# A change to a kernel

A Trainium2 kernel in raw Bass. Each change is traced through the code before it is run; then its result is given, and at the end why.

## The inputs

From the reference program:

~~~python
kernel_name = 'mk_adaln_attn_ffn_d1_seqx_r8_e214e0'
~~~

The reference program's inputs, by name, type and shape:

~~~text
x: float32 [8, 128, 512]
itok_B_0_7: int32 [8]
itok_B_0_23: int32 [8]
L0_cond_W: float32 [512, 512]
L0_cond_Wr: float32 [8, 512]
L0_cond_A: float32 [8, 16, 512]
L0_cond_B: float32 [8, 512, 16]
L0_attn_up_w: float32 [128, 512]
L0_attn_gate_w: float32 [128, 512]
L0_attn_local_point: float32 [128]
L0_attn_local_approx_output: float32 [512, 128]
L0_attn_fuse_weight: float32 [512, 128, 6]
L0_attn_discount_factor: float32 [6]
L0_attn_ffn_gate_w: float32 [1248, 512]
L0_attn_ffn_up_w: float32 [1248, 512]
L0_attn_ffn_down_w: float32 [512, 1248]
L0_cond2_W: float32 [512, 512]
L0_cond2_b: float32 [512]
L0_cond2_lora_As: float32 [32, 512, 16]
L0_cond2_lora_Bs: float32 [32, 16, 512]
L0_ffn_w1: float32 [1376, 512]
L0_ffn_w3: float32 [1376, 512]
L0_ffn_w2: float32 [512, 1376]
L0_ffn_lora_A1: float32 [16, 512]
L0_ffn_lora_B1: float32 [1376, 16]
L0_ffn_lora_A3: float32 [16, 512]
L0_ffn_lora_B3: float32 [1376, 16]
L0_ffn_lora_A2: float32 [16, 1376]
L0_ffn_lora_B2: float32 [512, 16]
~~~

## The kernel

This version passes the check below. Parts that the changes do not touch are left out, as marked.

~~~python
from contextlib import ExitStack
import concourse.bass as bass
from concourse import mybir
ALU = mybir.AluOpType
ACT = mybir.ActivationFunctionType
AX = mybir.AxisListType
F32 = mybir.dt.float32
F32R = mybir.dt.float32r
I32 = mybir.dt.int32
BF16 = mybir.dt.bfloat16
P = 128
BATCH, SEQ, D = 8, 128, 512
# ... lines 13 to 16 left out
KC = D // P
EXPERTS, RANK = 8, 16
# ... lines 19 to 32 left out
P_FFN = P_AP + 1 + ORDERS
PHASES = (((0, 5), (5, 5)), ((0, 6), (6, 5)))
CLASSIC = (0, 2)
RING = 4
WARM = 39
KS = 96
LO_A = slice(64, 96)
LO_B = slice(32, 64)
SU_LOADS = 6
S2_B = 3 * D
KB = TILES * RANK
TOP, BOTTOM = slice(0, KB), slice(KB, 2 * KB)
S_WR = 0
S_LP = S_WR + KC * EXPERTS
S_B2 = S_LP + 1
S_DISC = S_B2 + KC
S_REV = S_DISC + ORDERS
S_IOTA = S_REV + EXPERTS
S_MASK = S_IOTA + EXPERTS
S_ID = S_MASK + TILES
S_COLS = S_ID + P
FIRST = ([("x", 0, 0), ("w", 0, 0)] + [("x", 0, c) for c in range(1, KC)]
         + [("w", 0, 1), ("x", 1, 0), ("x", 1, 1), ("w", 0, 2), ("x", 1, 2), ("x", 1, 3), ("w", 0, 3)])
OUTPUTS = ([(0, c, slice(0, N), KC + c) for c in range(KC)] + [(1, c, slice(0, N), c) for c in range(KC - 1)]
           + [(1, KC - 1, slice(0, N // 2), KC - 1), (1, KC - 1, slice(N // 2, N), KC)])
SLOT = [p % RING for p in range(P_FFN)]
P_CHUNK, P_HALF, P_FULL = ([], []), [], []
for _s in range(2):
    for _ph, (_c0, _n) in enumerate(PHASES[_s]):
        for _i in range(_n):
            P_CHUNK[_s].append(len(SLOT))
# ... lines 64 to 70 stand in the diff
    if _s == 0:
        P_S13 = len(SLOT)
        P_S2 = P_S13 + 1
        P_W2 = P_S2 + 4
        SLOT += [3, 0, 1, 2, 3, 0, 1, 2, 3]
PIECES = len(SLOT)
PLANE = 7 * 256
PART1 = (slice(0, 256), slice(1536, 1792))
PART2 = (slice(256, 1792), slice(0, 1536))
RAW1 = (slice(0, 256), slice(2816, 3072))
RAW2 = (slice(512, 2048), slice(1024, 2560))
RAWS = {"A11": (0, 2816), "A21": (256, 2560), "A12": (512, 2304), "A22": (768, 2048)}
SUMS = {"S1": 1024, "S2": 1280, "S3": 1536, "S4": 1792}
OPERAND = {"A11": (0, 1536), "A12": (256, 1280), "A22": (512, 1024),
           "S1": (768, 0), "S2": (1024, 256), "S3": (1280, 512), "S4": (1536, 768)}
B11, B21, B22, T1, T2, T3, T4 = range(7)
B12 = T4
BANK_A, BANK_B, BANK_C, BANK_E = (2, 4), (3, 5), 1, 0
PASS = ((0, 2, 3, 1), (0, 4, 5, 1))
def x_count(h, c):
    return KC * h + c + 1
def place(s, c):
    for ph, (c0, n) in enumerate(PHASES[s]):
        if c0 <= c < c0 + n:
            return ph, c - c0, n
def build(nc, x, ids_b, slot_ids, small, pieces, lora_a, lora_b, stk_up, out):
    with ExitStack() as ctx:
        def sb(name, shape, dt=F32):
            return ctx.enter_context(nc.sbuf_tensor(name, shape, dt))
        def sem(name):
            return ctx.enter_context(nc.semaphore(name))
# ... lines 102 to 108 stand in the diff
        HF2 = [nc.alloc_sbuf_tensor_at(f"HF2{g}", [P, 2, N], F32, offset=G_AT + g * SLOT_BYTES) for g in (5, 7, 9, 11)]
        X = sb("X", [P, HALVES, KC, N])
        WU = sb("WU", [P, 2, 2, PLANE], F32R)
        DW = sb("DW", [P, 2, 2, N], F32R)
        raw = sb("raw", [P, 6, N])
        T = sb("T", [P, 8, N])
        ga_raw = sb("ga_raw", [P, BATCH * KC * RANK])
        sm = sb("sm", [P, S_COLS])
        idb = sb("idb", [P, BATCH], I32)
        idf = sb("idf", [P, BATCH])
        slot_i = sb("slot_i", [1, BATCH], I32)
        slot_f = sb("slot_f", [1, 3, BATCH])
        slot_ok = sb("slot_ok", [1, BATCH], I32)
        WR = sb("WR", [P, KC, 2, EXPERTS], F32R)
        warm = sb("warm", [P, P], BF16)
        unused = sb("unused", [P, 1])
        coef = sb("coef", [P, ORDERS])
        lang = sb("lang", [P, BATCH, EXPERTS])
        S13 = sb("S13", [KS, D], F32R)
        S2 = sb("S2", [KS, 4 * D], F32R)
        SU = sb("SU", [KS, 4 * P], F32R)
        su_raw = sb("su_raw", [KS, 4 * P])
        lg = sb("lg", [P, BATCH, EXPERTS])
        lg2 = sb("lg2", [P, BATCH, EXPERTS])
        eq = sb("eq", [P, 2, BATCH, EXPERTS])
        one1 = sb("one1", [P, BATCH, EXPERTS])
        one2 = sb("one2", [P, BATCH, EXPERTS])
        col = sb("col", [P, 8, BATCH])
        PS = ctx.enter_context(nc.psum_tensor("PS", [P, 8, N], F32))
        PB = [PS[:, i, :] for i in range(8)]
        raw_flat = raw[:].rearrange("p a n -> p (a n)")
        wu_flat = WU[:].rearrange("p a b n -> p (a b n)")
        def wu_at(k):
            return wu_flat[:, k:k + 2 * N].rearrange("p (b n) -> p b n", b=2)
        XS = [[HT[:, T2 + k // 2, k % 2] for k in range(KC)], [G[:, KC + k] for k in range(KC)]]
        CW = [G[:, k] for k in range(KC)]
        CA, CB, UPW, GATEW = G[:, 8], G[:, 9], DW[:, 0], DW[:, 1]
        GATED = [G[:, 10], G[:, 11]]
        APW = [wu_at(2 * N * m) for m in range(ORDERS + 1)]
        TERM = [[G[:, 2 * m + h] if m < ORDERS else DW[:, h] for m in range(ORDERS + 1)] for h in range(HALVES)]
        H = [[HT[:, (B11, B21)[c // 2], c % 2] for c in range(KC)], [HT[:, (B12, B22)[c // 2], c % 2] for c in range(KC)]]
        XS2 = [[HT[:, T1 + k // 2, k % 2] for k in range(KC)], [HT[:, T3, 0], HT[:, T3, 1], G[:, 10], G[:, 11]]]
        W2 = [G[:, 2 * k] for k in range(KC)]
        A2S = G[:, 8]
        B2S = DW
        MASKED = [wu_at(0), wu_at(2 * N)]
        gb_raw = T[:, 6:8, :]
        LT = T[0:2 * EXPERTS, 6:8, :]
        HFQ = [{B11: HF[:, 0, 0:2], B21: HF[:, 0, 2:4], B12: HF[:, 1, 0:2], B22: HF[:, 1, 2:4]},
               {B11: HF2[0][:], B21: HF2[1][:], B12: HF2[2][:], B22: HF2[3][:]}]
        LOGITS, LOWB, GATEST = (0, 2), (1, 6), (2, 0)
        LOGITST = LOGITS[0]
        BASE1 = ((3, 7, 4, 5), (0, 1, 2, 3))
        UPB, GATEB = (4, 6), (5, 7)
        APB = ((0, 1, 2, 3), (4, 5, 6, 7))
# ... lines 164 to 169 stand in the diff
        ids_in = sem("ids_in")
        slots_in = sem("slots_in")
        raw_in = [sem(f"raw_in{s}") for s in range(RING)]
        lora_a_in, lora_b_in = sem("lora_a_in"), sem("lora_b_in")
        su_in = sem("su_in")
        out_done = sem("out_done")
        warm_ready = sem("warm_ready")
        logits_t_done = sem("logits_t_done")
        logits_done = sem("logits_done")
        low_done = sem("low_done")
        gates_t_done = sem("gates_t_done")
        base_done = sem("base_done")
        upgate_done = sem("upgate_done")
        order_done = sem("order_done")
        approx_done = sem("approx_done")
        p1_done, p2_done, p3_done, p4_done = sem("p1_done"), sem("p2_done"), sem("p3_done"), sem("p4_done")
        p5_done, p6_done, p7_done = sem("p5_done"), sem("p6_done"), sem("p7_done")
        classic_done = sem("classic_done")
        half_read = sem("half_read")
        pass_done = sem("pass_done")
        down1_done, down2_done = sem("down1_done"), sem("down2_done")
        merge_done = sem("merge_done")
        hi_first = sem("hi_first")
        stacked_low = sem("stacked_low")
        hi_w = sem("hi_w")
        hi_x = sem("hi_x")
        hi_wr = sem("hi_wr")
        hi_low = sem("hi_low")
        hi_base = sem("hi_base")
# ... lines 199 to 201 left out
        silu = [sem("silu0"), sem("silu1")]
        copied_ab, copied_bc, copied_e = sem("copied_ab"), sem("copied_bc"), sem("copied_e")
# ... lines 204 to 219 left out
        base_ready = sem("base_ready")
# ... lines 221 to 238 left out
        merged = sem("merged")
# ... lines 240 to 243 left out
        def raw_slot(p):
            k = (0, 1, 4, 5)[SLOT[p]]
            return raw[:, k, :]
        def raw_count(p):
            return 16 * SLOT[:p + 1].count(SLOT[p])
        def before_in_slot(p):
            return max(q for q in range(p) if SLOT[q] == SLOT[p])
# ... lines 251 to 259 left out
        def fast(s, c):
            return c if s == 0 else C1 + c - CLASSIC[1]
        def unit(s, c):
            return C1 * s + c
        def merge_of(c):
            return c if c < 6 else 12 + (c - 6)
        MERGE_HALF, MERGE_FULL = 6, 17
        def par(s, c):
            return place(s, c)[1] % 2
        def wu_set(s, c):
            return (par(s, c) + s) % 2
        def wu_prior(s, c):
            ph, i, _ = place(s, c)
            return c - 2 if i >= 2 or place(s, c - 1)[1] % 2 == 1 else (c - 1 if i == 0 else c - 3)
        def g_pair(s, c, part):
            i = place(s, c)[1]
            return G[:, 2 * i:2 * i + 2, part, :]
        def g_of(s, c, h):
            return G[:, 2 * place(s, c)[1] + h]
        def full_w(s, j):
            return DW[:, j] if j < 2 else wu_at(2 * PLANE * (1 - s) + 2 * N * (j - 2))
        block = ctx.enter_context(nc.Block())
        @block.sync
        def _(sp):
            for kind, h, c in FIRST:
                if kind == "x":
                    sp.dma_start(X[:, h, c, :], x[h, c]).then_inc(x_in[h][c], 16)
                else:
                    sp.dma_start(raw_slot(P_CW + c), pieces[P_CW + c]).then_inc(raw_in[SLOT[P_CW + c]], 16)
            for p in range(RING, PIECES):
                sp.wait_ge(w_ready, before_in_slot(p) + 1)
                sp.dma_start(raw_slot(p), pieces[p]).then_inc(raw_in[SLOT[p]], 16)
            for n, (h, c, cols, _) in enumerate(OUTPUTS):
                sp.wait_ge(out_ready, n + 1)
                sp.dma_start(out[h, c, :, cols], X[:, h, c, cols]).then_inc(out_done, 16)
            sp.wait_ge(out_done, 16 * len(OUTPUTS))
        @block.gpsimd
        def _(pool):
# ... lines 298 to 308 stand in the diff
                for row in (b % TILES * RANK, KB + b % TILES * RANK):
                    pool.dma_start(gb_raw[row:row + RANK, b // TILES, :], lora_b[s]).then_inc(lora_b_in, 16)
            for q in range(1, SU_LOADS):
                pool.wait_ge(su_ready, q)
                pool.dma_start(su_raw[:], stk_up[q]).then_inc(su_in, 16)
        @block.scalar
        def _(act):
            def copy(o, i):
                return nc.scalar.activation(o, i, ACT.Copy)
            def x_hi(h, c):
                act.wait_ge(x_in[h][c], 16)
                copy(XS[h][c][:, 0, :], X[:, h, c, :]).then_inc(hi_x, 1)
            def w_hi(p, dst):
                act.wait_ge(raw_in[SLOT[p]], raw_count(p))
                copy(dst[:, 0, :], raw_slot(p)).then_inc(hi_w, 1)
            def gate_low(h):
                act.wait_ge(low_mul, h + 1)
                copy(GATED[h][:, 0, :], T[:, 2 + h, :]).then_inc(hi_low, 1)
            def base_hi(h, c):
                act.wait_ge(base_done, KC * h + c + 1)
                hi = copy(H[h][c][:, 0, :], PB[BASE1[h][c]][:])
                if h == 0:
                    hi = copy(HF[:, 0, c, :], PB[BASE1[h][c]][:])
                hi.then_inc(hi_base, 1)
            act.wait_ge(warm_ready, 1)
            nc.scalar.activation(unused[:], warm[:, 0:1], ACT.Exp)
            for kind, h, c in FIRST:
                if kind == "x":
                    x_hi(h, c)
# ... lines 338 to 363 left out
            for m in range(ORDERS + 1):
                p = P_AP + m
                act.wait_ge(raw_in[SLOT[p]], raw_count(p))
# ... lines 367 to 390 left out
            def part1_hi(s, c, free, n):
                act.wait_ge(free, n)
                p = P_CHUNK[s][c]
                if s == 0:
                    act.wait_ge(raw_in[SLOT[p]], raw_count(p))
                else:
                    act.wait_ge(merged, merge_of(c) + 1)
                k = par(s, c)
                copy(WU[:, wu_set(s, c), 0, PART1[k]], raw_flat[:, RAW1[k]]).then_inc(hi_w, 1)
            def part2_hi(s, c, free, n):
                act.wait_ge(free, n)
                act.wait_ge(sums_done, fast(s, c) + 1)
                k = par(s, c)
                copy(WU[:, wu_set(s, c), 0, PART2[k]], raw_flat[:, RAW2[k]]).then_inc(hi_w, 1)
            def half_hi(s, q):
# ... lines 406 to 408 left out
                if s == 0:
                    act.wait_ge(raw_in[SLOT[p]], raw_count(p))
                else:
                    act.wait_ge(merged, MERGE_HALF + q + 1)
                copy(DW[:, q % 2, 0, :], raw_slot(p)).then_inc(hi_w, 1)
            def full_hi(s, j):
                if j == 0:
                    act.wait_ge(half_read, (5, 11)[s])
                if j == 2:
                    act.wait_ge(p4_done, fast(s, (8, 9)[s]) + 1)
                p = P_FULL[s] + j
                if s == 0:
                    act.wait_ge(raw_in[SLOT[p]], raw_count(p))
                else:
                    act.wait_ge(merged, MERGE_FULL + j + 1)
                copy(full_w(s, j)[:, 0, :], raw_slot(p)).then_inc(hi_w, 1)
            def copy_ab(s, c, free, n):
                k = par(s, c)
                act.wait_ge(free, n)
                act.wait_ge(p1_done, fast(s, c) + 1)
                copy(PB[BANK_B[k]], PB[BANK_A[k]]).then_inc(copied_ab, 1)
            def copy_bc(s, c, free, n):
                act.wait_ge(free, n)
                act.wait_ge(p6_done, fast(s, c) + 1)
                copy(PB[BANK_C], PB[BANK_B[par(s, c)]]).then_inc(copied_bc, 1)
            def copy_e(s, c):
                if fast(s, c):
                    act.wait_ge(added_d, fast(s, c))
                act.wait_ge(p5_done, fast(s, c) + 1)
                copy(T[:, 4, :], PB[BANK_E]).then_inc(copied_e, 1)
            def silu_of(s, c, h, done, n, bank):
                act.wait_ge(done, n)
                if unit(s, c):
                    act.wait_ge(g_mul[h], unit(s, c))
                nc.scalar.activation(T[:, h, :], PB[bank], ACT.Silu).then_inc(silu[h], 1)
            def fast_silu(s, c, h):
                k = par(s, c)
                silu_of(s, c, h, (p2_done, p3_done)[h], fast(s, c) + 1, (BANK_A, BANK_B)[h][k])
            def g_hi(s, c):
                for h in range(HALVES):
                    act.wait_ge(g_mul[h], unit(s, c) + 1)
                copy(g_pair(s, c, 0), T[:, 2:4, :]).then_inc(hi_g, 1)
            def steady(s, c):
                part1_hi(s, c + 1, p4_done, fast(s, wu_prior(s, c + 1)) + 1)
                copy_bc(s, c, g_mul[0], unit(s, c))
                g_hi(s, c - 1)
                copy_e(s, c)
                part2_hi(s, c + 1, p4_done, fast(s, wu_prior(s, c + 1)) + 1)
                fast_silu(s, c, 0)
                copy_ab(s, c + 1, silu[1], unit(s, c - 1) + 1)
                fast_silu(s, c, 1)
            def su_hi(q):
                act.wait_ge(su_in, 16 * (q + 1))
                if q:
                    act.wait_ge(merge_done, merge_of(2 * q - 1) + 1)
                copy(SU[:], su_raw[:]).then_inc(hi_su, 1)
# ... lines 465 to 517 left out
            act.wait_ge(raw_in[SLOT[P_S13]], raw_count(P_S13))
            copy(S13[:], raw_slot(P_S13)[0:KS]).then_inc(hi_w, 1)
            for k in range(4):
                act.wait_ge(raw_in[SLOT[P_S2 + k]], raw_count(P_S2 + k))
                copy(S2[:, k * D:(k + 1) * D], raw_slot(P_S2 + k)[0:KS]).then_inc(hi_w, 1)
# ... lines 523 to 558 left out
            act.wait_ge(merged, 1)
# ... lines 560 to 567 left out
            act.wait_ge(merged, 2)
# ... lines 569 to 577 left out
            copy_ab(1, 2, g_mul[1], unit(1, 0) + 1)
# ... lines 579 to 584 left out
            copy_bc(1, 2, g_mul[1], unit(1, 1) + 1)
# ... lines 586 to 588 left out
            copy_ab(1, 3, g_mul[0], unit(1, 1) + 1)
# ... lines 590 to 595 left out
            copy_bc(1, 5, g_mul[0], unit(1, 5))
# ... lines 597 to 604 left out
            part1_hi(1, 6, p4_done, fast(1, 4) + 1)
            part2_hi(1, 6, p4_done, fast(1, 4) + 1)
            copy_ab(1, 6, pass_added, 8 + 3)
            su_hi(4)
            part1_hi(1, 7, p4_done, fast(1, 5) + 1)
            copy_bc(1, 6, pass_added, 8 + 8)
            copy_e(1, 6)
            part2_hi(1, 7, p4_done, fast(1, 5) + 1)
# ... lines 613 to 620 left out
            copy_bc(1, 10, g_mul[0], unit(1, 10))
# ... lines 622 to 631 left out
        def _(dve):
# ... lines 633 to 686 left out
            def base_lo(h, c):
                dve.wait_ge(hi_base, KC * h + c + 1)
                lo(H[h][c][:, 1, :], PB[BASE1[h][c]][:], H[h][c][:, 0, :]).then_inc(base_ready, 1)
# ... lines 690 to 774 left out
            def sums(s, c):
                p = P_CHUNK[s][c]
                if s == 0:
                    for k in range(2):
                        dve.wait_ge(raw_in[SLOT[p + k]], raw_count(p + k))
                else:
                    dve.wait_ge(merged, merge_of(c) + 1)
                if fast(s, c):
# ... lines 783 to 788 left out
                V.tensor_tensor(sum_at("S2"), sum_at("S1"), raws(s, c, "A11"), ALU.subtract).then_inc(dve_step, 1)
                dve.wait_ge(dve_step, n + 3)
                V.tensor_tensor(sum_at("S4"), raws(s, c, "A12"), sum_at("S2"), ALU.subtract).then_inc(sums_done, 1)
# ... lines 792 to 802 left out
            def full_lo(s, j):
                w_lo(P_FULL[s] + j, full_w(s, j))
            def add_b(s, c):
                bank = PB[BANK_B[par(s, c)]]
                dve.wait_ge(copied_bc, fast(s, c) + 1)
                dve.wait_ge(copied_e, fast(s, c) + 1)
                V.tensor_tensor(bank, bank, T[:, 4, :], ALU.add).then_inc(added_b, 1)
            def add_d(s, c):
                dve.wait_ge(p7_done, fast(s, c) + 1)
                V.tensor_tensor(T[:, 5, :], PB[BANK_C], T[:, 4, :], ALU.add).then_inc(added_d, 1)
            def mul0(s, c):
                dve.wait_ge(p4_done, fast(s, c) + 1)
                dve.wait_ge(silu[0], unit(s, c) + 1)
                V.tensor_tensor(T[:, 2, :], PB[BANK_C], T[:, 0, :], ALU.mult).then_inc(g_mul[0], 1)
            def mul1(s, c):
                dve.wait_ge(added_d, fast(s, c) + 1)
                dve.wait_ge(silu[1], unit(s, c) + 1)
                V.tensor_tensor(T[:, 3, :], T[:, 5, :], T[:, 1, :], ALU.mult).then_inc(g_mul[1], 1)
            def g_lo(s, c):
                dve.wait_ge(hi_g, unit(s, c) + 1)
                lo(g_pair(s, c, 1), T[:, 2:4, :], g_pair(s, c, 0)).then_inc(g_ready, 1)
            def steady(s, c):
                mul0(s, c - 1)
                if s and c % 2 == 0:
                    su_lo(c // 2 + 1)
                sums(s, c + 1)
                part1_lo(s, c + 1)
                g_lo(s, c - 1)
                add_b(s, c)
                add_d(s, c)
                part2_lo(s, c + 1)
            def pass_add(s, ph):
                for n, bank in enumerate(PASS[ph]):
                    o, h = 2 * ph + n // 2, n % 2
                    dve.wait_ge(pass_done, 8 * s + 4 * ph + n + 1)
                    V.tensor_tensor(X[:, h, o, :], PB[bank], X[:, h, o, :], ALU.add).then_inc(pass_added, 1)
            def su_lo(q):
                dve.wait_ge(hi_su, q + 1)
                V.tensor_tensor(SU[LO_B], su_raw[LO_B], f32(SU[LO_B]), ALU.subtract).then_inc(su_ready, 1)
            def merge_chunk(c):
                p = P_CHUNK[1][c]
                for k in range(2):
                    dve.wait_ge(raw_in[SLOT[p + k]], raw_count(p + k))
                dve.wait_ge(merge_done, merge_of(c) + 1)
                at = 0 if par(1, c) == 0 else 2048
                dst = raw_flat[:, at:at + 2 * N]
                update = PS[:, 6:8, :].rearrange("p b n -> p (b n)")
                V.scalar_tensor_tensor(dst, update, SCALING, dst, ALU.mult, ALU.add).then_inc(merged, 1)
            def merge_piece(p, n, bank):
                dve.wait_ge(raw_in[SLOT[p]], raw_count(p))
                dve.wait_ge(merge_done, n + 1)
                V.scalar_tensor_tensor(raw_slot(p), PB[bank], SCALING, raw_slot(p), ALU.mult, ALU.add).then_inc(merged, 1)
# ... lines 855 to 861 stand in the diff
            steps[0] += 2
            q1 = HFQ[0]
            dve.wait_ge(dve_step, steps[0])
            t_add(q1[B11], q1[B12], q1[B11])
            t_add(T[:, 6:8, :], q1[B22], q1[B12])
            dve.wait_ge(t_made, 1)
            t_add(q1[B22], q1[B22], q1[B11])
            dve.wait_ge(t_made, 3)
            t_add(q1[B21], q1[B21], q1[B22])
            t_lo(T1, q1[B11], 1)
            dve.wait_ge(t_made, 4)
            t_lo(T4, q1[B21], 2)
            t_lo(T2, q1[B22], 3)
            t_lo(T3, T[:, 6:8, :], 4)
            sums(0, 0)
            part1_lo(0, 0)
            part2_lo(0, 0)
            for h in range(HALVES):
                for c in range(KC):
                    dve.wait_ge(approx_done, KC * h + c + 1)
                    V.tensor_tensor(X[:, h, c, :], PB[APB[h][c]][:], X[:, h, c, :], ALU.add).then_inc(res_added, 1)
            sums(0, 1)
            part1_lo(0, 1)
            add_b(0, 0)
            add_d(0, 0)
            part2_lo(0, 1)
            mul1(0, 0)
            for c in range(1, 4):
                steady(0, c)
# ... lines 891 to 893 left out
            g_lo(0, 3)
            add_b(0, 4)
            add_d(0, 4)
# ... lines 897 to 899 left out
            g_lo(0, 4)
# ... lines 901 to 910 left out
            add_b(0, 5)
            add_d(0, 5)
# ... lines 913 to 919 left out
            g_lo(0, 8)
            add_b(0, 9)
            full_lo(0, 1)
            add_d(0, 9)
# ... lines 924 to 926 left out
            g_lo(0, 9)
# ... lines 928 to 931 left out
            for k in range(4):
                dve.wait_ge(hi_w, P_S2 + k + 1)
                rows, cols = LO_A if k < 3 else LO_B, slice(k * D, (k + 1) * D)
                V.tensor_tensor(S2[rows, cols], raw_slot(P_S2 + k)[rows], f32(S2[rows, cols]), ALU.subtract).then_inc(w_ready, 1)
# ... lines 936 to 961 left out
            def base2_lo(h, c):
                dve.wait_ge(hi_base, KC * (HALVES + h) + c + 1)
                lo(H[h][c][:, 1, :], q2[((B11, B21), (B12, B22))[h][c // 2]][:, c % 2, :], H[h][c][:, 0, :]).then_inc(base_ready, 1)
# ... lines 965 to 970 left out
            def classic_mul(c, h):
                dve.wait_ge(classic_done, 4 * c + 2 * h + 2)
                dve.wait_ge(silu[h], unit(1, c) + 1)
# ... lines 974 to 983 left out
            dve.wait_ge(base_ready, 4 * KC)
# ... lines 985 to 1000 left out
            g_lo(1, 0)
# ... lines 1002 to 1007 left out
            classic_mul(1, 1)
            dve.wait_ge(t_made, 8)
            t_lo(T4, q2[B21], 8)
            g_lo(1, 1)
            su_lo(2)
            sums(1, 3)
            part1_lo(1, 3)
            add_b(1, 2)
            add_d(1, 2)
            part2_lo(1, 3)
            merge_chunk(4)
            mul1(1, 2)
            for c in range(3, 5):
                steady(1, c)
                if c == 3:
                    merge_chunk(5)
                else:
                    merge_half(0)
                mul1(1, c)
            mul0(1, 4)
            half_lo(1, 0)
            g_lo(1, 4)
            add_b(1, 5)
            merge_half(1)
            add_d(1, 5)
            half_lo(1, 1)
            mul1(1, 5)
            mul0(1, 5)
            g_lo(1, 5)
            merge_half(2)
# ... lines 1038 to 1045 stand in the diff
            merge_chunk(6)
            sums(1, 6)
            part1_lo(1, 6)
            part2_lo(1, 6)
            merge_chunk(7)
            pass_add(1, 1)
            su_lo(4)
            sums(1, 7)
            part1_lo(1, 7)
            add_b(1, 6)
            add_d(1, 6)
            part2_lo(1, 7)
            merge_chunk(8)
            mul1(1, 6)
            for c in range(7, 10):
                steady(1, c)
                if c < 9:
# ... lines 1063 to 1079 stand in the diff
            g_lo(1, 10)
            merge_full(4)
            full_lo(1, 4)
            for n, (h, c, cols, bank) in enumerate(OUTPUTS):
                dve.wait_ge(down2_done, n + 1)
                V.tensor_tensor(X[:, h, c, cols], PB[bank][:, cols], X[:, h, c, cols], ALU.add).then_inc(out_ready, 1)
        @block.tensor
        def _(pe):
            def product(o, w, xx, cols, start, stop):
                pe.matmul(o, w[:, 1, cols], xx[:, 0, :], start=start, stop=False)
                pe.matmul(o, w[:, 0, cols], xx[:, 1, :], start=False, stop=False)
                return pe.matmul(o, w[:, 0, cols], xx[:, 0, :], start=False, stop=stop)
            def chunk(k):
                return slice(k * P, (k + 1) * P)
            def logits(h, k):
                bank, xk = PB[LOGITS[h]], XS[h][k]
                if k:
                    pe.matmul(bank[0:EXPERTS, :], WR[:, k, 0, :], xk[:, 1, :], start=False, stop=False,
                              skip_group_check=True)
                mm = pe.matmul(bank[0:2 * EXPERTS, :], WR[:, k, :, :].rearrange("p a e -> p (a e)"), xk[:, 0, :],
                               start=(k == 0), stop=(k == KC - 1))
                if k == 0:
                    pe.matmul(bank[0:EXPERTS, :], WR[:, k, 0, :], xk[:, 1, :], start=False, stop=False,
                              skip_group_check=True)
                if k == KC - 1:
                    mm.then_inc(logits_t_done, 1)
            def transpose_logits():
                for h in range(HALVES):
                    pe.wait_ge(logits_copied, HALVES)
                    for t in range(TILES):
                        a = (TILES * h + t) * 2 * EXPERTS
                        mm = pe.transpose(PB[LOGITST][:, a:a + 2 * EXPERTS], LT[:, h, chunk(t)],
                                          sm[0:2 * EXPERTS, S_ID:S_ID + 2 * EXPERTS])
                mm.then_inc(logits_done, 1)
            def low_rank(h, w, bank, ready, count, between=None):
                for k in range(KC):
# ... lines 1116 to 1118 left out
                    mm = product(PB[bank][:], w, XS[h][k], chunk(k), k == 0, k == KC - 1)
                mm.then_inc(low_done, 1)
            def base(xs, banks, ws, p0, frees, between=None):
                for k in range(KC):
# ... lines 1123 to 1125 left out
                    for o in range(KC):
                        if k == 0 and frees[o] is not None:
                            pe.wait_ge(*frees[o])
                        product(PB[banks[o]][:], ws[k], xs[k], chunk(o), k == 0, False)
            def add_low(h, banks, w, low, n):
                pe.wait_ge(low_ready, n)
                for o in range(KC):
                    product(PB[banks[o]][:], w, low, chunk(o), False, True).then_inc(base_done, 1)
            def transpose_gates(h):
                pe.wait_ge(gates_done, h + 1)
                for t in range(TILES):
                    mm = pe.transpose(PB[GATEST[h]][:, chunk(t)], T[:, 4 + h, chunk(t)], sm[:, S_ID:S_ID + P])
# ... lines 1138 to 1141 left out
            def base_0(k, between=None):
                pe.wait_ge(x_ready, x_count(0, k))
                pe.wait_ge(*((w_ready, P_CW + k + 1) if k else (first_ready, 1)))
                for o in range(KC):
# ... lines 1146 to 1149 left out
                    product(PB[BASE1[0][o]], CW[k], XS[0][k], chunk(o), k == 0, False)
# ... lines 1151 to 1170 left out
            base(XS[1], BASE1[1], CW, P_CW, [(gates_copied, 2), (low_mul, 1), (gates_copied, 1), (base_ready, 1)])
            frees = {0: (base_ready, 3), 1: (base_ready, 4), 2: (low_mul, 2), 3: (base_ready, 2)}
            for h in range(HALVES):
                for k in range(2):
                    pe.wait_ge(w_ready, (P_UP, P_GATE)[k] + 1)
                    pe.wait_ge(*frees[2 * h + k])
                    for c in range(KC):
                        pe.wait_ge(base_ready, KC * h + c + 1)
                        mm = product(PB[(UPB, GATEB)[k][h]][:], (UPW, GATEW)[k], H[h][c], chunk(c), c == 0, c == KC - 1)
# ... lines 1180 to 1182 left out
            for m, h in [(0, 0), (1, 0), (0, 1), (1, 1)] + [(m, h) for m in range(2, ORDERS + 1) for h in range(HALVES)]:
                pe.wait_ge(w_ready, P_AP + m + 1)
                pe.wait_ge(term_ready, split_count(h, m))
                for o in range(KC):
                    if m == 0 and h == 0:
                        pe.wait_ge(base_ready, KC + o + 1)
# ... lines 1189 to 1191 left out
                    mm = product(PB[APB[h][o]][:], APW[m], TERM[h][m], chunk(o), m == 0, m == ORDERS)
# ... lines 1193 to 1198 left out
            def fast_product(s, c, weight, moving, bank, start):
                w, at = WU[:, wu_set(s, c)], OPERAND[weight][par(s, c)]
                for kc in range(2):
                    cols, xx = slice(at + kc * P, at + (kc + 1) * P), HT[:, moving, kc]
                    pe.matmul(bank, w[:, 1, cols], xx[:, 0, :], start=start and kc == 0, stop=False, skip_group_check=not start)
                    pe.matmul(bank, w[:, 0, cols], xx[:, 1, :], start=False, stop=False, skip_group_check=not start)
                    mm = pe.matmul(bank, w[:, 0, cols], xx[:, 0, :], start=False, stop=kc == 1, skip_group_check=not start)
# ... lines 1206 to 1210 left out
            def p5(s, c, free, n, t=0):
# ... lines 1212 to 1215 left out
                fast_product(s, c, "S1", T1, PB[BANK_E], True).then_inc(p5_done, 1)
            def p6(s, c, t=0):
                piece_ready(s, c, 1)
                pe.wait_ge(copied_ab, fast(s, c) + 1)
                if t:
                    pe.wait_ge(t_ready, t)
                fast_product(s, c, "S2", T2, PB[BANK_B[par(s, c)]], False).then_inc(p6_done, 1)
            def p2(s, c):
                pe.wait_ge(copied_ab, fast(s, c) + 1)
                fast_product(s, c, "A12", B21, PB[BANK_A[par(s, c)]], False).then_inc(p2_done, 1)
            def p7(s, c, t=0):
                pe.wait_ge(copied_bc, fast(s, c) + 1)
# ... lines 1228 to 1230 left out
            def p3(s, c):
                pe.wait_ge(added_b, fast(s, c) + 1)
                fast_product(s, c, "S4", B22, PB[BANK_B[par(s, c)]], False).then_inc(p3_done, 1)
            def p4(s, c, t=0):
                pe.wait_ge(added_d, fast(s, c) + 1)
# ... lines 1236 to 1238 left out
            def fast_chunk(s, c, after, e_free=None, next_free=None, t=(0, 0, 0, 0)):
                p6(s, c, t[1])
                p5(s, c, *(e_free or (copied_e, fast(s, c))), t=t[0])
                p2(s, c)
                p7(s, c, t[2])
                after()
                if next_free:
                    p1(s, c + 1, *next_free)
                p3(s, c)
                p4(s, c, t[3])
            def nothing():
                pass
            def half_step(s, n, ready=None):
# ... lines 1252 to 1254 left out
                pe.wait_ge(g_ready, unit(s, j) + 1)
                for k, bank in enumerate(PASS[ph]):
# ... lines 1257 to 1259 left out
                    mm = product(PB[bank], DW[:, n // 2 % 2], g_of(s, j, k % 2), slice(a, a + P), j == 0, j == count - 1)
# ... lines 1261 to 1264 left out
                        pe.wait_ge(pass_done, 8 * s + 4 * ph + 4)
                        pe.nop().then_inc(half_read, 1)
                    else:
                        mm.then_inc(half_read, 1)
            def down(s, h, j, done):
                c0, n = PHASES[s][1]
                pe.wait_ge(w_ready, P_FULL[s] + j + 1)
                pe.wait_ge(g_ready, unit(s, c0 + j) + 1)
                for o in range(KC):
                    mm = product(PB[DOWNB[h][o]], full_w(s, j), g_of(s, c0 + j, h), chunk(o), j == 0, j == n - 1)
                    if j == n - 1:
                        mm.then_inc(done, 1)
            def merge_mm(c):
                even = par(1, c) == 0
                pe.wait_ge(su_ready, c // 2 + 1)
                for d in range(KC):
                    bank = PB[6 + (d // 2 if even else 1 - d // 2)].rearrange("p (k a n) -> p a k n", k=2, a=2)[:, d % 2]
                    mm = pe.matmul(bank, S13[:, chunk(d)], SU[:, c % 2 * 2 * P:(c % 2 + 1) * 2 * P], start=True, stop=True)
                mm.then_inc(merge_done, 1)
            def merge_up(c):
                if c:
                    pe.wait_ge(merged, merge_of(c))
                merge_mm(c)
            def merge_half(q):
                pe.wait_ge(merged, MERGE_HALF + q)
                for k in range(2):
                    n = 2 * q + k
                    ph, j = n // 6, n % 6
                    mm = pe.matmul(PB[7][:, k * 256:(k + 1) * 256], S2[:, chunk(j)],
                                   S2[:, S2_B + ph * 256:S2_B + (ph + 1) * 256], start=True, stop=True)
# ... lines 1295 to 1304 stand in the diff
            p2(0, 0)
            p7(0, 0, 4)
            p1(0, 1, res_added, 5)
            p3(0, 0)
            p4(0, 0)
            for c in range(1, 4):
                fast_chunk(0, c, nothing, next_free=(silu[0], unit(0, c - 1) + 1))
            fast_chunk(0, 4, nothing)
            ready = [[(copied_e, 5), (silu[0], 5), (silu[1], 5), (g_mul[0], 5)],
                     [(pass_added, 1), (silu[0], 4), (silu[1], 4), (pass_added, 4)]]
            for n in range(9):
                half_step(0, n, ready[n // 5])
            p1(0, 5, pass_added, 2)
            half_step(0, 9)
            fast_chunk(0, 5, nothing, (pass_added, 5), (pass_added, 6))
            for c in range(6, 9):
                fast_chunk(0, c, nothing, next_free=(silu[0], unit(0, c - 1) + 1))
            fast_chunk(0, 9, nothing)
            for h in range(HALVES):
                for j in range(5):
                    down(0, h, j, down1_done)
            def low_rank2(h):
                bank = PB[LOW2B[h]]
                pe.wait_ge(lora_ready, h + 1)
                for k in range(KC):
                    pe.wait_ge(x1_ready, x_count(h, k))
                    both = A2S[:, h, chunk(k)]
                    if k:
                        pe.matmul(bank[TOP, :], both[:, TOP], XS2[h][k][:, 1, :], start=False, stop=False,
                                  skip_group_check=True)
                    mm = pe.matmul(bank[:], both, XS2[h][k][:, 0, :], start=(k == 0), stop=(k == KC - 1))
                    if k == 0:
                        pe.matmul(bank[TOP, :], both[:, TOP], XS2[h][k][:, 1, :], start=False, stop=False,
                                  skip_group_check=True)
                mm.then_inc(low_done, 1)
            def add_low2(h):
                pe.wait_ge(low_ready, HALVES + h + 1)
                pe.wait_ge(stacked_low, h + 1)
                for o in range(KC):
                    pe.matmul(PB[BASE2[h][o]][:], B2S[:, h, 1, chunk(o)], MASKED[h][:, 1, :], start=False, stop=False)
                    pe.matmul(PB[BASE2[h][o]][:], B2S[:, h, 0, chunk(o)], MASKED[h][:, 0, :], start=False,
                              stop=True).then_inc(base_done, 1)
            pe.wait_ge(x1_done, 1)
            low_rank2(0)
            base(XS2[0], BASE2[0], W2, P_W2, [(x1_done, 2), (x1_done, 3), (x1_done, 4), (x1_done, KC + 1)])
            pe.wait_ge(lora_ready, HALVES + 1)
            add_low2(0)
            pe.wait_ge(x1_done, KC + 2)
            low_rank2(1)
            def merge_first():
                pe.wait_ge(w_ready, P_S13 + 1)
                for k in range(2):
                    pe.wait_ge(base_ready, HALVES * KC + k + 2)
                merge_up(0)
            base(XS2[1], BASE2[1], W2, P_W2, [(x1_done, KC + 3), (x1_done, KC + 4), (low_mul, HALVES + 1), (base_ready, 2 * KC + 1)],
                 merge_first)
            add_low2(1)
            merge_up(1)
            def classic(c, h, k, free, n):
                piece_ready(1, c, 1)
                pe.wait_ge(free, n)
                w = WU[:, wu_set(1, c)]
                for d in range(KC):
                    if c == 0 and k == 0:
                        pe.wait_ge(base_ready, (HALVES + h) * KC + d + 1)
                    a = 2 * (d // 2) + k
                    a = (a if par(1, c) == 0 else 3 - a) * 256 + d % 2 * P
                    mm = product(PB[CLASSB[c][h][k]], w, H[h][d], slice(a, a + P), d == 0, d == KC - 1)
# ... lines 1373 to 1380 stand in the diff
            merge_up(3)
            classic(1, 1, 0, silu[0], unit(1, 0) + 1)
            p1(1, 2, silu[1], unit(1, 0) + 1)
            classic(1, 1, 1, g_mul[0], unit(1, 0) + 1)
            fast_chunk(1, 2, lambda: merge_up(4), (silu[1], unit(1, 1) + 1), (silu[0], unit(1, 1) + 1), (5, 6, 7, 8))
            fast_chunk(1, 3, lambda: merge_up(5), next_free=(silu[0], unit(1, 2) + 1))
            pe.wait_ge(w_ready, P_S2 + 4)
            fast_chunk(1, 4, lambda: merge_half(0), next_free=(silu[0], unit(1, 3) + 1))
            fast_chunk(1, 5, lambda: merge_half(1))
            merge_half(2)
            last = unit(1, 5) + 1
            ready = [[(copied_e, fast(1, 5) + 1), (silu[0], last - 1), (silu[1], last - 1), (g_mul[0], last)],
                     [(pass_added, 8 + 1), (silu[0], last), (silu[1], last), (pass_added, 8 + 4)]]
# ... lines 1394 to 1402 stand in the diff
                half_step(1, n, ready[n // 6])
# ... lines 1404 to 1416 stand in the diff
                    pe.wait_ge(out_ready, 1)
                for j in range(5):
                    mm = product(PB[bank][:, cols], full_w(1, j), g_of(1, 6 + j, h)[:, :, cols], chunk(o), j == 0, j == 4)
                mm.then_inc(down2_done, 1)
def kernel(**inputs):
    import numpy as np
    import concourse.bacc as bacc
    from concourse.bass_utils import run_bass_kernel_spmd
    a = {k: np.asarray(v) for k, v in inputs.items()}
    def by_chunk(w):
        return w.T.reshape(-1, P, w.shape[0]).transpose(1, 0, 2)
    def padded(w, rows):
        return np.concatenate([w, np.zeros((rows - w.shape[0],) + w.shape[1:], w.dtype)])
    def wide(w):
        return np.concatenate([w, np.zeros((w.shape[0], D - w.shape[1]), w.dtype)], axis=1)
    xs = a["x"].reshape(HALVES, N, KC, P).transpose(0, 2, 3, 1)
    pieces = list(by_chunk(a["L0_cond_W"]).transpose(1, 0, 2))
    pieces.append(by_chunk(a["L0_cond_A"].reshape(EXPERTS * RANK, D)).reshape(P, D))
    pieces.append(a["L0_cond_B"].transpose(0, 2, 1).reshape(EXPERTS * RANK, D))
    pieces.append(by_chunk(a["L0_attn_up_w"]).reshape(P, D))
    pieces.append(by_chunk(a["L0_attn_gate_w"]).reshape(P, D))
    pieces.append(a["L0_attn_local_approx_output"].T)
    pieces += list(a["L0_attn_fuse_weight"].transpose(2, 1, 0))
    def ffn(gate, up, down, phases, between):
        chunks = sum(n for _, n in phases)
        g, u = (by_chunk(padded(w, chunks * P)).reshape(P, KC, chunks, P) for w in (gate, up))
        down = padded(down.T, chunks * P).reshape(chunks, P, D)
        got = []
        for ph, (c0, n) in enumerate(phases):
            for i in range(n):
                for k in (slice(0, 2), slice(2, 4)):
                    pair = [w[:, k, c0 + i].reshape(P, D // 2) for w in (g, u)]
                    got.append(np.concatenate(pair if i % 2 == 0 else pair[::-1], axis=1))
            if ph == 0:
                halves = [down[c0 + j][:, s * D // 2:(s + 1) * D // 2] for s in range(2) for j in range(n)]
# ... lines 1452 to 1457 left out
    stacks = [np.concatenate([w] * 3) for w in
              [a13] + [padded(wide(a2[:, k:k + D]), 32) for k in range(0, C2 * P, D)] + [padded(a["L0_ffn_lora_B2"].T, 32)]]
# ... lines 1460 to 1465 left out
    stk_up = np.zeros((SU_LOADS, 2, 2 * RANK, 2, P), np.float32)
    for c in range(C2):
        for k, b in enumerate((b1, b3)):
            stk_up[c // 2, c % 2, k * RANK:(k + 1) * RANK, k if c % 2 == 0 else 1 - k] = b[:, c]
    stk_up = stk_up.transpose(0, 2, 1, 3, 4).reshape(SU_LOADS, 2 * RANK, 4 * P)
# ... lines 1471 to 1478 left out
        np.eye(P, dtype=np.float32),
    ], axis=1)
    arrays = {
# ... lines 1482 to 1488 left out
        "stk_up": np.concatenate([stk_up] * 3, axis=1),
# ... lines 1490 to 1499 left out
    return got.transpose(0, 3, 1, 2).reshape(BATCH, SEQ, D)
~~~

## The check

Each version is built for the chip and then run in the instruction-level simulator with its race detector on. The run must end, and the outputs must be finite and agree with the reference within bounds. A version can fail by a data race, a semaphore race, a deadlock, NaN or inf, wrong values, a read of memory that it has not written, or a refusal by the build. The simulator fills memory that was never written with NaN and refuses most reads of bytes that still belong to an earlier tile.

## Change 1, to the kernel above

~~~diff
--- before.py
+++ after.py
@@ -64,7 +64,7 @@
             SLOT += [0, 1] if _i % 2 == 0 else [3, 2]
         if _ph == 0:
             P_HALF.append(len(SLOT))
-            SLOT += [2, 3, 0, 1, 2] if _s == 0 else [0, 1, 2, 3, 2, 3]
+            SLOT += [2, 3, 2, 3, 2] if _s == 0 else [0, 1, 2, 3, 2, 3]
         else:
             P_FULL.append(len(SLOT))
             SLOT += [2, 3, 0, 1, 2]
@@ -102,7 +102,7 @@
         AT = 16512
         SLOT_BYTES = 2 * N * 4
         HT_AT, G_AT = AT, AT + 14 * SLOT_BYTES
-        sb("arena", [P, (26 * SLOT_BYTES + 64) // 4])
+        sb("arena", [P, 26 * SLOT_BYTES // 4])
         HT = nc.alloc_sbuf_tensor_at("HT", [P, 7, 2, 2, N], F32R, offset=HT_AT)
         G = nc.alloc_sbuf_tensor_at("G", [P, 12, 2, N], F32R, offset=G_AT)
         HF = nc.alloc_sbuf_tensor_at("HF", [P, HALVES, KC, N], F32, offset=HT_AT + T2 * 2 * SLOT_BYTES)
@@ -164,6 +164,7 @@
         CLASSB = (((0, 1), (2, 3)), ((4, 5), (0, 1)))
         DOWNB = ((4, 5, 6, 7), (0, 1, 2, 3))
         LOW2B = (4, 1)
+        MERGEB = (6, 7, 6, 7, 6)
         BASE2 = ((5, 6, 7, 0), (2, 3, 4, 5))
         x_in = [[sem(f"x_in{h}{c}") for c in range(KC)] for h in range(HALVES)]
         small_in = sem("small_in")
@@ -298,11 +299,11 @@
             pool.dma_start(sm[:], small).then_inc(small_in, 16)
             pool.dma_start(idb[:], ids_b).then_inc(ids_in, 16)
             pool.dma_start(slot_i[:], slot_ids).then_inc(slots_in, 16)
-            pool.dma_start(su_raw[:], stk_up[0]).then_inc(su_in, 16)
             pool.wait_ge(slots_ok, 1)
             for b in range(BATCH):
                 s = pool.value_load(slot_ok[0:1, b:b + 1], min_val=0, max_val=SLOTS - 1)
                 pool.dma_start(ga_raw[:, b * KC * RANK:(b + 1) * KC * RANK], lora_a[s]).then_inc(lora_a_in, 16)
+            pool.dma_start(su_raw[:], stk_up[0]).then_inc(su_in, 16)
             pool.wait_ge(t_ready, 4)
             for b in range(BATCH):
                 s = pool.value_load(slot_ok[0:1, b:b + 1], min_val=0, max_val=SLOTS - 1)
@@ -855,7 +856,7 @@
             def merge_half(q):
                 merge_piece(P_HALF[1] + q, MERGE_HALF + q, 7)
             def merge_full(j):
-                merge_piece(P_FULL[1] + j, MERGE_FULL + j, (6, 7, 6, 7, 0)[j])
+                merge_piece(P_FULL[1] + j, MERGE_FULL + j, MERGEB[j])
             for k in range(2):
                 V.tensor_tensor(HF[:, 1, 2 * k:2 * k + 2, :], f32(HT[:, (B12, B22)[k], :, 0, :]),
                                 f32(HT[:, (B12, B22)[k], :, 1, :]), ALU.add).then_inc(dve_step, 1)
@@ -1038,8 +1039,8 @@
             half_lo(1, 2)
             merge_half(3)
             half_lo(1, 3)
+            merge_half(4)
             pass_add(1, 0)
-            merge_half(4)
             half_lo(1, 4)
             merge_half(5)
             half_lo(1, 5)
@@ -1063,17 +1064,17 @@
                     merge_chunk(c + 2)
                 else:
                     merge_full(0)
+                    merge_full(1)
                 mul1(1, c)
             mul0(1, 9)
             full_lo(1, 0)
-            merge_full(1)
+            g_lo(1, 9)
+            add_b(1, 10)
+            merge_full(2)
             full_lo(1, 1)
-            g_lo(1, 9)
-            merge_full(2)
-            add_b(1, 10)
+            add_d(1, 10)
+            merge_full(3)
             full_lo(1, 2)
-            merge_full(3)
-            add_d(1, 10)
             full_lo(1, 3)
             mul1(1, 10)
             mul0(1, 10)
@@ -1295,10 +1296,7 @@
                 mm.then_inc(merge_done, 1)
             def merge_full(j):
                 pe.wait_ge(merged, MERGE_FULL + max(j - 1, 0))
-                bank = (6, 7, 6, 7, 0)[j]
-                if bank == BANK_E:
-                    pe.wait_ge(copied_e, fast(1, 10) + 1)
-                pe.matmul(PB[bank], S2[:, chunk(6 + j)], S2[:, S2_B:S2_B + D], start=True, stop=True).then_inc(merge_done, 1)
+                pe.matmul(PB[MERGEB[j]], S2[:, chunk(6 + j)], S2[:, S2_B:S2_B + D], start=True, stop=True).then_inc(merge_done, 1)
             p1(0, 0, res_added, 3)
             p5(0, 0, res_added, 1, t=1)
             p6(0, 0, 3)
@@ -1373,8 +1371,8 @@
                 mm.then_inc(classic_done, 1)
             classic(0, 0, 0, base_ready, HALVES * KC + 4)
             classic(0, 0, 1, low_mul, HALVES + 2)
+            classic(0, 1, 0, base_ready, 3 * KC + 1)
             merge_up(2)
-            classic(0, 1, 0, base_ready, 3 * KC + 1)
             classic(0, 1, 1, base_ready, 3 * KC + 2)
             classic(1, 0, 0, base_ready, 3 * KC + 3)
             classic(1, 0, 1, base_ready, 3 * KC + 4)
@@ -1394,9 +1392,9 @@
             for n in range(12):
                 if n in (2, 4, 6):
                     merge_half(2 + n // 2)
-                if n == 8:
+                if n == 7:
                     merge_up(6)
-                if n == 10:
+                if n == 9:
                     merge_up(7)
                 if n == 11:
                     p1(1, 6, pass_added, 8 + 2)
@@ -1404,13 +1402,15 @@
             fast_chunk(1, 6, lambda: merge_up(8), (pass_added, 8 + 5), (pass_added, 8 + 6))
             for c in range(7, 9):
                 fast_chunk(1, c, lambda: merge_up(c + 2), next_free=(silu[0], unit(1, c - 1) + 1))
-            fast_chunk(1, 9, lambda: merge_full(0), next_free=(silu[0], unit(1, 8) + 1))
-            def merge_rest():
-                for j in range(1, 5):
-                    merge_full(j)
-            fast_chunk(1, 10, merge_rest)
-            pe.wait_ge(merged, MERGE_FULL + 4)
+            def merge_two(j):
+                merge_full(j)
+                merge_full(j + 1)
+            fast_chunk(1, 9, lambda: merge_two(0), next_free=(silu[0], unit(1, 8) + 1))
+            fast_chunk(1, 10, lambda: merge_two(2))
+            merge_full(4)
             for j in range(5):
+                if j == 2:
+                    pe.wait_ge(merged, MERGE_FULL + 5)
                 down(1, 0, j, down2_done)
             for h, o, cols, bank in OUTPUTS[KC:]:
                 if bank >= KC:
~~~

### Trace

1. The hunks in order.
   - `SLOT` for the first layer's half pieces becomes [2,3,2,3,2]; raw rows and the `raw_in` and `w_ready` chain follow it.
   - `arena` loses 64 bytes.
   - `MERGEB = (6, 7, 6, 7, 6)` is new. It feeds the DVE `merge_full` and, in a later hunk, the PE one, so merge 4 moves from bank 0 to bank 6.
   - The load of `stk_up[0]` moves after the lora_a loads.
   - DVE `merge_half(4)` moves ahead of `pass_add(1, 0)`.
   - DVE `merge_full` 1, 2 and 3 move relative to `full_lo`, `g_lo`, `add_b` and `add_d`.
   - PE `merge_full` loses its `copied_e` wait.
   - `merge_up(2)` moves behind `classic(0, 1, 0)`.
   - `merge_up(6)` and `merge_up(7)` move to n = 7 and n = 9.
   - The PE tail becomes two pairs of merges, then `merge_full(4)`, then `down`. The wait for merged ≥ MERGE_FULL + 4 ahead of `down` goes, and a wait for MERGE_FULL + 5 appears at j == 2.

2. Half slots. Half 2 now reloads slot 2 after half 0, half 3 reloads slot 3 after half 1, and half 4 reloads slot 2 after half 2. `before_in_slot` computes each wait, so no live slot is overwritten. Chunk 5 takes slots 0 and 1, freed by chunk 4. Could `sums(0, 5)` stand before `half_lo(0, 2)` on DVE? SP would then stop at half 4 and never load chunk 5. Those DVE lines are left out, so nothing printed shows that cycle.

3. Arena. SLOT_BYTES is 2·512·4 = 4096. HT takes 14 slots and G takes 12, so G ends at 16512 + 106496 = 123008. The new arena is exactly 106496 bytes, so it covers G if its own base is 16512. The allocator's base is not printed and the Trainium skill does not say what lies above the 16 KiB scratch. This stays open and carries no finding.

4. `su_raw`. Its first reader is `su_hi(0)`, behind `act.wait_ge(su_in, 16 * (q + 1))`. The next writer, load q = 1, waits for su_ready ≥ 1. The moved issue changes only time.

5. The mid-kernel moves on PE.
   - `merge_up(2)` still waits for merged ≥ 2 before rewriting banks 6 and 7. `classic(0, 1, 0)` writes bank 2, so swapping the two shares no bank.
   - At n = 7, `merge_up(6)` needs merged ≥ 12, which is halves 0 to 5. Half 5's matmul was issued at n = 6. Its DVE step follows `half_lo(1, 4)`, whose DW[0] was last read by step n = 5. PE has issued all of that.
   - At n = 9, `merge_up(7)` needs merged ≥ 13, which is chunk 6 after `half_lo(1, 5)`. DW[1] was last read at n = 7, so this can be met too.
   - `merge_half(4)` needs merge_done for half 4, issued at n = 4. That comes before pass 0 finishes at n = 5, so moving it ahead of `pass_add` adds no cycle.

6. Merges 0 to 3. The merged count is 17 once chunk 10 is merged.
   - PE merges 0 and 1 both wait for 17, so chunk 10's update has left banks 6 and 7.
   - Merge 2 (bank 6) waits for 18, which means merge 0 was read. Merge 3 (bank 7) waits for 19, which means merge 1 was read.
   - Raw slots: full 0 and full 1 take slots 2 and 3, freed by chunk 9. Full 2 and full 3 take slots 0 and 1, freed by `part1_lo(1, 10)` and `part2_lo(1, 10)`.
   - DVE `add_b(1, 10)` now precedes `merge_full(2)`. It needs `copied_bc` and `copied_e` for chunk 10. The ACT order around `copy_e(1, 10)` is left out, so a cycle can be neither shown nor excluded there.

7. Merge 4. PE waits for merged ≥ MERGE_FULL + 3 = 20, so merge 2 has been read out of bank 6. The matmul into bank 6 is then ordered after its previous reader. Dropping the `copied_e` wait is right, because bank 0 is no longer used.

8. What comes next on PE? `down(1, 0, 0, ...)` waits for `w_ready, P_FULL[s] + j + 1` and `g_ready, unit(s, c0 + j) + 1`, which here are full 0 ready and chunk 6's G ready. It then runs `product(PB[DOWNB[h][o]], ...)`. `DOWNB = ((4, 5, 6, 7), (0, 1, 2, 3))`, so h = 0 writes banks 4, 5, 6 and 7, and `j == 0` gives start=True.
   - o = 2 overwrites bank 6, where `merge_full(4)` has just put its update.
   - o = 3 overwrites bank 7, where merge 3's update lies.

9. Does anything hold PE until DVE has read those banks?
   - For bank 7, DVE `merge_full(3)` raises merged to 21, but merge 4's matmul waited only for 20. The old line waited for MERGE_FULL + 4 = 21 and is removed. Could p4(1, 10) order it? It waits for `added_d` of chunk 10, and DVE issues `add_d(1, 10)` before `merge_full(3)`, so it does not cover that read.
   - For bank 6, the DVE `merge_full(4)` comes after `full_lo(1, 3)`, `mul1(1, 10)`, `mul0(1, 10)` and `g_lo(1, 10)`. It raises merged to 22. `pe.wait_ge(merged, MERGE_FULL + 5)` stands only at `if j == 2`, after j = 0 and j = 1 have written banks 4 to 7.
   - w_ready for j = 0 is raised by `full_lo(1, 0)`, and for j = 1 by `full_lo(1, 1)`. Both stand before DVE `merge_full(3)`. No wait closes this.

10. Is the pair also a hang? At j = 2 PE waits for 22. DVE can reach `merge_full(4)`, since p4(1, 10) is issued, merge_done 22 has been raised and full 4's slot 2 is freed by `full_lo(1, 0)`. The printed lines show no cycle. `scalar_tensor_tensor` would read `PB[6]` with down partial sums, beside or after PE's writes. The Trainium skill's PSUM page says a TensorE write and a VectorE access to one bank and quadrant at once collide, and that hardware neither arbitrates nor stalls.

11. Weighing. Banks 6 and 7 are written by `down(1, 0, 0)` with no order against the DVE reads in merges 4 and 3. That missing order does not depend on timing, and the race detector should report it. Wrong values would follow in the last down weight piece, but a race is the nearer report. The arena base and the left-out ACT and DVE orders are lesser uncertainties. The forecast is a data race on PSUM.

Verdict before the run: it fails with a data race (chance of passing: 4 in 100).

### Result

The version failed with a data race.

~~~text
PsumBankConflict: PSUM bank conflict (core 0): PE WRITE(PS) and the earlier DVE READ(PS) both use PSUM bank 7, partitions 0-31, and nothing orders them: the earlier instruction is DVE instruction #439 and engine PE is only synchronized with DVE instructions through #438.
Prior Instruction I-2249 : DVE TensorScalarPtr wait:S[merge_done]>=21 out=[dt.float32@raw_set+512:[[3072, 128], [1, 512]]] in=[dt.float32@PS_set+3584:[[4096, 128], [1, 512]], 2, dt.float32@raw_set+512:[[3072, 128], [1, 512]]] op0=AluOpType.mult reverse0=False op1=AluOpType.add reverse1=False apply_transpose=False is_tensor_scalar_addr=False is_scalar_tensor_tensor=True is_tensor_tensor_scan=False negate_second_output=False  update:S[merged]++1
Current Instruction I-4674 :  PE Matmult out=[dt.float32@PS_set+3584:[[4096, 128], [1, 512]]] in=[dt.float32r@G_50_set:[[12288, 128], [1, 512]], dt.float32r@DW_set+896:[[2048, 128], [1, 128]]] start_tensor_calc=True stop_tensor_calc=False tile_size=(128, 128) tile_position=(0, 0) 
~~~

## Trying a fix

Step 9 found this. The message's bank 7 read, waiting for merge_done >= 21, is DVE `merge_full(3)`; the PE write is `down(1, 0, 0)` at o = 3. Merged >= 22 must precede the first `down`, which also covers the bank 6 read of `merge_full(4)`.

~~~diff
--- before.py
+++ after.py
@@ -1409,7 +1409,6 @@
             fast_chunk(1, 10, lambda: merge_two(2))
             merge_full(4)
+            pe.wait_ge(merged, MERGE_FULL + 5)
             for j in range(5):
-                if j == 2:
-                    pe.wait_ge(merged, MERGE_FULL + 5)
                 down(1, 0, j, down2_done)
             for h, o, cols, bank in OUTPUTS[KC:]:
~~~

The count 22 comes from DVE `merge_full(4)`, after both reads, so banks 6 and 7 are free before `start=True`. That DVE step needs p4 of chunk 10, merge_done 22 and slot 2, none of which needs a `down`, so no cycle appears in the printed lines. The run already reached `merge_full(3)`, which clears the moved `add_b` and `add_d`. The left-out ACT order near the tail remains a small risk. Chance of passing: 91 in 100.

The patched version passed the check.

The run confirms that the wait for 22 ahead of the first `down` closes the race and builds no cycle; the patched version was not run on a chip. It cures the fault and keeps merge 4 in bank 6. It gives up the placement at `if j == 2`, so the first two `down` trips can no longer run beside `merge_full(4)` on DVE. The wait must precede the first trip's write to bank 6 at o = 2, not the whole of the first `down`: only the products at o = 0 and o = 1 of that trip, into banks 4 and 5, come before it and share no bank with the two reads. The bank 6 pair was not tested alone.

## Why change 1 failed

The rule is in the message and on the Trainium skill's PSUM page: accesses by two engines to one bank and quadrant must be ordered. By that page the hardware neither arbitrates nor stalls, and colliding reads return wrong data, so results on a chip would be wrong where the two overlap. Without an overlap they are wrong too if the PE write comes before the DVE read, which then takes partial sums of `down` for its update.

Before the change, the wait for `MERGE_FULL + 4` ahead of `down` covered bank 7, and merge 4 in bank 0 stayed out of banks 4 to 7.

The trace in hindsight. The forecast before the change was right. Steps 8 and 9 decided it and hold: `down` opens banks 6 and 7, and the wait for 22 stands behind two of its trips. Their bank 6 pair was not the one reported; the patched version orders it by the same wait.

Steps 2, 3 and 6 left doubts on unprinted lines: the DVE order around chunk 5, the arena base and the ACT order around `copy_e(1, 10)`. The patched version keeps those hunks and passes, so none of the three fails this check.

To carry over. When a scratch result moves to another PSUM bank, or a wait is moved inside a loop, list every bank that the PE writes after it on that path. For each bank, check that a wait, or a chain of waits, orders the first of those writes after every earlier ScalarE or VectorE access to the same bank and quadrant, and after the read of any result still held there. The wait may stand anywhere before that bank's first write, as long as it stands behind the PE instructions that its count needs.
